# A change to a kernel

A Trainium2 kernel in raw Bass. Each change is traced through the code before it is run; then its result is given, and at the end why.

## The inputs

The reference program's inputs, by name, type and shape:

~~~text
L0_attn_x: float32 [32, 256, 128]
L0_attn_Wq: float32 [128, 128]
L0_attn_bq: float32 [128]
L0_attn_Wk: float32 [128, 128]
L0_attn_bk: float32 [128]
L0_attn_Wv: float32 [128, 128]
L0_attn_bv: float32 [128]
L0_attn_Wo: float32 [128, 128]
L0_attn_bo: float32 [128]
L0_attn_prior_lambda: float32 []
L0_ffn_gate_w: float32 [12, 128]
L0_ffn_expert_bias: float32 [12]
L0_ffn_w1: float32 [8, 256, 128]
L0_ffn_w2: float32 [8, 128, 256]
~~~

## The kernel

This version passes the check below. Parts that the changes do not touch are left out, as marked.

~~~python
from contextlib import ExitStack
import concourse.bass as bass
from concourse import mybir
F32 = mybir.dt.float32
F32R = mybir.dt.float32r
BF16 = mybir.dt.bfloat16
I32 = mybir.dt.int32
ALU = mybir.AluOpType
ACT = mybir.ActivationFunctionType
AX = mybir.AxisListType
P = 128
def wait(eng, sem, value):
    if not (isinstance(value, int) and value <= 0):
        eng.wait_ge(sem, value)
def alone(eng, waits_met):
    eng.sem_inc(waits_met, 1)
def bc(ap, axis, n):
    ap = ap.unsqueeze(axis)
    shape = list(ap.shape)
    shape[axis] = n
    return ap.broadcast_to(shape)
def build(nc, x, wq, bq, wk, bk, wv, bv, wo, bo, lam, gate, ebias, w1, w2, ident, tri, prior, out, reach):
    N, D = x.shape
    E = gate.shape[1]
    FE = w1.shape[1] // 256
    L = prior.shape[0]
    H, HD = 16, 8
    TILES = N // P
    NBATCH = N // L
    G, J = 4, 4
    KT = L // P
    QSCALE = float(HD) ** -0.5
# ... lines 33 to 51 left out
    assert reach <= L // 2 - 32
# ... lines 53 to 123 left out
    assert D == P and FE * 256 == w1.shape[1] and KT == 2 and G * J == H and E == 12 and FE == 8
    ROOM = {q: (CAP[q], NTH[q] % 2) for q in ROUTED}
    xg_all = {(n, i): nc.dram_tensor(f"xg{n}_{i}", (n * GS, 2 * D), BF16).ap() for n, i in sorted(set(ROOM.values()))}
    yg_all = {(n, i): nc.dram_tensor(f"yg{n}_{i}", (n * GS + 16, D), F32).ap() for n, i in sorted(set(ROOM.values()))}
    kq_kept = nc.dram_tensor("kq_kept", (P, 4, L), BF16).ap()
    PARTS = {room: {ROOM[3]: 2, ROOM[4]: 5}.get(room, 1) for room in ROOM.values()}
    xg = {q: xg_all[ROOM[q]] for q in ROUTED}
    yg = {q: yg_all[ROOM[q]] for q in ROUTED}
    with ExitStack() as ctx:
        def sb(name, shape, dt=F32):
            return ctx.enter_context(nc.sbuf_tensor(name, shape, dt))
        def sem(name):
            return ctx.enter_context(nc.semaphore(name))
        x_all = sb("x_all", [P, TILES * D])
        big = sb("big", [P, 2 * YB * D])
        w1_f = big[:, 0:FE * 256].rearrange("p (e f) -> p e f", f=256)
        y_back = big[:].rearrange("p (t c d) -> p t c d", c=2, d=D)
        probs = sb("probs", [P, 2, J, 2 * L])
# ... lines 142 to 149 left out
        zeros = sb("zeros", [P, 2 * D], BF16)
# ... lines 151 to 157 left out
        xn = sb("xn", [P, XB, D])
        xs = sb("xs", [P, 2, TS, 2 * D], BF16)
# ... lines 160 to 201 left out
        y_rows = sb("y_rows", [P, RY, 2, D])
        wstage = sb("wstage", [P, 4, P])
        wq_s = sb("wq_s", [P, P])
        wq_hi = sb("wq_hi", [P, P], BF16)
        wq_lo = sb("wq_lo", [P, P], BF16)
        wk_hi = sb("wk_hi", [P, P], BF16)
        wk_lo = sb("wk_lo", [P, P], BF16)
        wv_hi = sb("wv_hi", [P, P], BF16)
# ... lines 210 to 216 stand in the diff
        thirds_f = sb("thirds_f", [96, 32])
        thirds = sb("thirds", [96, 32], BF16)
        a_stats = sb("a_stats", [P, KT, 6])
        a_meanvar = sb("a_meanvar", [P, KT, 2])
        a_var_eps = sb("a_var_eps", [P, KT])
        a_rstd = sb("a_rstd", [P, KT])
        a_xn = sb("a_xn", [P, KT, D])
        a_xt_hi = sb("a_xt_hi", [P, L], BF16)
        a_xt_lo = sb("a_xt_lo", [P, L], BF16)
        kq_hi = sb("kq_hi", [P, 2, L], BF16)
        kq_lo = sb("kq_lo", [P, 2, L], BF16)
        k_op = sb("k_op", [P, 2, G, L], BF16)
        q_in = sb("q_in", [P, 2, G, L], BF16)
        q_op = sb("q_op", [P, G, L], BF16)
        v_op = sb("v_op", [P, 2, KT, H // 2, 3, 16])
        row_max = sb("row_max", [P, 2, 2, KT, J])
        max_cols = sb("max_cols", [P, 2, 2, KT, J, 32], BF16)
        ot_sb = sb("ot_sb", [P, 2, L])
        rden = sb("rden", [P, KT, H])
        o_n = sb("o_n", [P, KT, D])
        o_t = sb("o_t", [P, L])
        bias_parts = sb("bias_parts", [P, 3, D], BF16)
        three_rows = sb("three_rows", [P, P], BF16)
        banks = ctx.enter_context(nc.psum_tensor("banks", [P, 8, 512], F32))
        x_in = [sem(f"x_in{s}") for s in range(HALF)]
        consts_in, w1_in, w2_in, gate_in, attn_in = (
            sem("consts_in"), sem("w1_in"), sem("w2_in"), sem("gate_in"), sem("attn_in"))
        zero_in = {k: sem(f"zero_in{k[0]}_{k[1]}") for k in xg_all}
        out_stored = sem("out_stored")
        pool_set, dve_set, pool_split, ffn_ready, tri_ready, attn_ready, attn_pool_ready = (
            sem("pool_set"), sem("dve_set"), sem("pool_split"), sem("ffn_ready"), sem("tri_ready"), sem("attn_ready"),
# ... lines 248 to 253 stand in the diff
            "step gap_ready tanh_ready weights_ready chosen_ready ranked_done ranks_read "
            "owners_ready slots_ready zero_ready zero_added low_ready mix_ready").split()}
        C = {n: sem(f"c_{n}") for n in (
            "up_done h_ready down_done y_ready").split()}
        scattered = [sem(f"scattered{i}") for i in range(2)]
        cols_in = [sem(f"cols_in{i}") for i in range(RX // 2)]
        y_out = [sem(f"y_out{i}") for i in range(RY // 2)]
        gathered = [sem(f"gathered{t}") for t in range(YB)]
        kq_in = [sem(f"kq_in{i}") for i in range(2)]
        kq_out = sem("kq_out")
        combined, dense_added = sem("combined"), sem("dense_added")
        A = {n: sem(f"a_{n}") for n in (
            "stats_done var_ready rstd_ready rstd_step norm_step xn_ready xn_turned xt_hi_ready xt_ready "
            "kq_done kq_hi_ready kq_ready v_done v_ready "
# ... lines 268 to 273 left out
        def tile_cols(t, n=1):
            return x_all[:, bass.ds(t * D, n * D)]
        block = ctx.enter_context(nc.Block())
        @block.sync
        def _(sp):
            x_tiles = x.rearrange("(n p) d -> p n d", p=P)
            xv = x_all[:].rearrange("p (n d) -> p n d", d=D)
            def load_x(q):
                t0, nt = SEG[q]
                sp.dma_start(xv[:, t0:t0 + nt, :], x_tiles[:, t0:t0 + nt, :]).then_inc(x_in[q], 16)
            def clear(n, i, part=0):
                rows = xg_all[n, i].rearrange("(n p) c -> p n c", p=P)
                k = 2 * n // PARTS[n, i]
                sp.dma_start(rows[:, part * k:part * k + k, :], bc(zeros[:], 1, k)).then_inc(zero_in[n, i], 16)
                if part:
                    return
                sp.dma_start(yg_all[n, i][n * GS:n * GS + 16, :], zeros[0:16, :].bitcast(F32)).then_inc(zero_in[n, i], 16)
            load_x(0)
            sp.dma_start(ident_f[:], ident).then_inc(consts_in, 16)
            sp.dma_start(tri_f[:], tri).then_inc(consts_in, 16)
            sp.dma_start(gate_t[:], gate).then_inc(gate_in, 16)
            sp.dma_start(ebias_b[:], ebias.broadcast_to([P, E])).then_inc(gate_in, 16)
            load_x(1)
            sp.dma_start(big[:, 0:FE * 256], w1).then_inc(w1_in, 16)
            sp.dma_start(w_all[:].bitcast(F32).rearrange("p (e f) -> p e f", e=FE)[:, :, 256:512],
                         w2.rearrange("p (e f) -> p e f", e=FE)).then_inc(w2_in, 16)
            for n, w in enumerate((wq, wk, wv, wo)):
# ... lines 301 to 307 stand in the diff
                sp.dma_start(band[32 * r:32 * r + 32, :],
                             prior[L // 2 - 32:L // 2, L // 2 - 32 - reach:L // 2 + reach]).then_inc(attn_in, 16)
            load_x(2)
            sp.wait_ge(pool_set, 1)
            clear(*ROOM[0])
            clear(*ROOM[2])
            def load_cols(q, g):
                pair = (EB[q] + g) // 2
                both = min(2, groups[q] - g)
                if g == 0:
                    sp.wait_ge(scattered[NTH[q] % 2], landed(q))
                if pair >= RX // 2:
                    sp.wait_ge(C["up_done"], LAST[pair - RX // 2])
                sp.dma_start_transpose(x_cols[:, pair % (RX // 2), :, 0:both * GS],
                                       xg[q][g * GS:(g + both) * GS, :]).then_inc(cols_in[pair % (RX // 2)], 16)
            def store_y(q, g):
                m = EB[q] + g
                both = min(2, groups[q] - g)
                if g == 0:
                    used = [i for i in ROUTED if i < q and ROOM[i] == ROOM[q]]
                    wait(sp, combined, TE[used[-1]] if used else 0)
                wait(sp, C["y_ready"], GB[q] + g + both)
                rows = yg[q][g * GS:(g + both) * GS, :]
                sp.dma_start(rows.rearrange("(a p j) d -> p a (j d)", a=both, p=P),
                             y_rows[:, m % RY:m % RY + both].rearrange("p a j d -> p a (j d)")
                             ).then_inc(y_out[m // 2 % (RY // 2)], 16)
            def store_out(q):
                t0, nt = SEG[q]
                if q in DENSE:
                    sp.wait_ge(dense_added, DE[q])
                else:
                    sp.wait_ge(combined, TE[q])
                sp.dma_start(out_tiles[:, t0:t0 + nt, :], xv[:, t0:t0 + nt, :]).then_inc(out_stored, 16)
# ... lines 341 to 354 left out
            def keep_rows(b):
                sp.wait_ge(A["kq_hi_ready"], b + 1)
                sp.wait_ge(A["kq_ready"], b + 1)
                wait(sp, kq_in[(b - 1) % 2], 96 * ((b - 1) // 2 + 1))
                for part, rows in enumerate((kq_hi, kq_lo)):
                    sp.dma_start(kq_kept[:, 2 * part:2 * part + 2, :], rows[:]).then_inc(kq_out, 16)
            def operand_row(b, i):
                if i == 0:
                    sp.wait_ge(kq_out, 32 * (b + 1))
                    wait(sp, A["shift_ready"], 2 * (b - 1))
                if i == 3:
                    wait(sp, A["st_done"], 16 * (b - 1))
                dst, which, part = ((q_in, 0, (0, 1, 0)), (k_op, 1, (0, 0, 1)))[i // 3]
                sp.dma_start(
# ... lines 369 to 374 left out
            for b in range(-1, NBATCH - 2):
# ... lines 376 to 388 left out
            experts(5, RX, NBATCH - 1)
# ... lines 390 to 396 left out
            sp.wait_ge(out_stored, 16 * (NSEG - HALF))
        U, Y, GR, GD, TF = (0, 1), (2, 3), 4, 5, 7
        ST, MX, PV, M = (0, 1), (2, 3, 4), 5, (6, 7)
        RB, RK = 6, 0
        @block.tensor
        def _(pe):
            def turn_tokens(q, k):
# ... lines 404 to 407 left out
                for t in range(t1 - t0):
                    mm = pe.transpose(banks[:, TF, bass.ts(t, P)], xn[:, (OFF[q] + t0 + t) % XB, :], ident_f[:])
                mm.then_inc(R["xn_turned"], 1)
            def gate_logits(q, k):
# ... lines 412 to 415 left out
                if q == 7:
                    pe.wait_ge(A["ot_ready"], NBATCH)
                t0, t1 = chunk(q, k)
                for t in range(t1 - t0):
                    mm = pe.matmul(banks[:, GD if q in DENSE else GR, bass.ts(t0 + t, E)], xt_f[:, m % 2, bass.ts(t, P)], gate_t[:],
                                   start=True, stop=True)
                mm.then_inc(R["gate_done"], 1)
            def count_ranks(q):
# ... lines 424 to 427 left out
                pe.matmul(banks[:, RB, RK:RK + nt * E], tri_h[:], chosen[:, 0:nt * E], start=True, stop=False,
                          skip_group_check=True)
                for k in range(1, nt + 1):
                    mm = pe.matmul(banks[:, RB, RK + k * E:RK + (nt + 1) * E], ones_h[:],
# ... lines 432 to 454 left out
            def up(q, g, e):
# ... lines 456 to 459 left out
                hi, lo = (x_cols[:, m // 2 % (RX // 2), part, bass.ts(m % 2, GS)] for part in range(2))
                first_layer(n, hi, lo, e)
            def first_layer(n, hi, lo, e):
                for c in range(2):
                    o = banks[:, U[n % 2], bass.ts(c, GS)]
                    w_hi = w_all[:, bass.ds(e + c * P, P)]
                    w_lo = w_all[:, bass.ds(e + 256 + c * P, P)]
# ... lines 467 to 470 left out
            def dense_up(q, g):
# ... lines 472 to 475 left out
                first_layer(n, xd_hi[:, bass.ts(g // FE, GS)], xd_lo[:, bass.ts(g // FE, GS)], g % FE * WE)
# ... lines 477 to 486 left out
            def down(q, g, e):
# ... lines 488 to 492 left out
                for c in range(2):
                    w = w_all[:, bass.ds(e + 512 + 2 * c * P, 2 * P)].bitcast(F32)
                    for j in range(2):
                        o = banks[:, Y[m // 2 % 2], bass.ts(2 * (m % 2) + j, P)]
                        mm = pe.matmul(o, h_f[:, n % 4, bass.ds(c * GS + j * P, P)], w, start=c == 0 and j == 0,
# ... lines 498 to 502 left out
            def experts(q, nxt=None, b=None, held=None):
# ... lines 504 to 507 left out
                for g in range(ng + 2):
# ... lines 509 to 515 left out
                        down(q, g - 2, held.pop(g - 2))
                    for what, i in at.get(g, ()):
                        if what == "turn":
                            turn_tokens(nxt, i)
                        if what == "gate":
                            gate_logits(nxt, i)
                        if what == "ranks":
                            count_ranks(nxt)
# ... lines 524 to 529 stand in the diff
                        project(0)
                    if q == 0 and g == 8:
                        pe.wait_ge(R["xtf_ready"], K0[3])
                        values(0)
                    if q == 0 and g == 15:
                        turn_tokens_of(1)
                    if q == 0 and g == 17:
                        project(1)
            def banks_left(b):
                pe.wait_ge(A["max_done"], 16 * b + 10 if b < NBATCH else 16 * b)
                wait(pe, A["ot_ready"], b - 1)
                wait(pe, A["shift_ready"], 2 * b + 1 if b < NBATCH else 2 * b)
# ... lines 542 to 550 left out
            def turn_tokens_of(b):
# ... lines 552 to 554 left out
                for t in range(KT):
                    mm = pe.transpose(banks[:, M[0], bass.ts(t, P)], a_xn[:, t, :], ident_f[:])
                mm.then_inc(A["xn_turned"], 1)
            def project(b):
                wait(pe, A["xt_ready"], b + 1)
                for which, w_hi, w_lo in ((0, wq_hi, wq_lo), (1, wk_hi, wk_lo)):
                    o = banks[:, M[0], bass.ts(which, L)]
                    pe.matmul(o, w_hi[:], a_xt_hi[:], start=True, stop=False)
                    pe.matmul(o, w_hi[:], a_xt_lo[:], start=False, stop=False)
                    pe.matmul(o.rearrange("p (t c) -> p t c", t=KT), bias_parts[:, which, :], bc(three_rows[:], 1, KT),
                              start=False, stop=False)
                    mm = pe.matmul(o, w_lo[:], a_xt_hi[:], start=False, stop=True)
                mm.then_inc(A["kq_done"], 1)
            def values(b):
# ... lines 569 to 575 stand in the diff
                mm.then_inc(A["v_done"], 1)
            def raw_half(rb, par, v, k):
                gp, qt, j = raw_tile(v)
                r, g = 32 * j, 2 * gp + k
                return pe.matmul(banks[:, MX[(16 * rb + v) % 3], bass.ts(k, L)],
                                 q_in[r:r + 32, par, g, bass.ts(qt, P)], k_op[r:r + 32, par, g, :],
                                 start=k == 0, stop=True, skip_group_check=True)
            def score_half(b, par, u, k):
                gp, kt, j = u // 8, u % 8 // 4, u % 4
                r, g = 32 * j, 2 * gp + k
                return pe.matmul(banks[:, ST[u % 2], bass.ts(k, L)], k_op[r:r + 32, par, g, bass.ts(kt, P)],
# ... lines 587 to 602 left out
            def add_band(bank, tile, r):
                i = 4 * tile + r
                c0, c1 = max(0, 32 * i - reach), min(L, 32 * i + 32 + reach)
                first = c0 - 32 * i + reach
                return pe.matmul(banks[32 * r:32 * r + 32, bank, :].rearrange("p (k c) -> p k c", k=2)[:, :, c0:c1],
                                 thirds[:], bc(band_parts[:, first:first + c1 - c0], 1, 2),
# ... lines 609 to 619 left out
            def weighted(b, par, w):
                gp, kt, k = w // 4, w % 4 // 2, w % 2
                wait(pe, A["exp_done"], 16 * b + 4 * (w // 2) + 4)
                if w == 0:
                    wait(pe, A["v_ready"], b + 1)
                    wait(pe, A["ot_ready"], b)
                for j in range(J):
                    v = v_op[:, par, kt, J * k + j].rearrange("p s c -> p (s c)")[:, bass.ds(16 * gp, 32)]
                    mm = pe.matmul(banks[32 * j:32 * j + 32, PV, bass.ts(k, L)], v,
                                   probs[:, w // 2 % 2, j, bass.ts(k, L)],
                                   start=w == 0, stop=gp == 1 and kt == 1, skip_group_check=True)
                mm.then_inc(A["pv_done"], 1)
            def turn_cols(b, par, gp):
                wait(pe, A["cols_ready"], 2 * b + gp + 1)
                o = banks[:, M[1], :].bitcast(BF16)
                for k in range(2):
                    for qt in range(KT):
                        mm = pe.transpose(o[:, bass.ts(2 * k + qt, P)],
                                          max_cols[:, gp, k, qt].rearrange("p j c -> p (j c)"), ident_h[:])
                mm.then_inc(A["cols_turned"], 1)
            def turn(b, par, ahead=True, main=True, behind=True, then=None, held=None):
                nxt = 1 - par
                for s in range(8):
                    rb, rpar, v = (b, par, 2 * s + 10) if s < 3 else (b + 1, nxt, 2 * s - 6)
                    raws = main if s < 3 else ahead
# ... lines 645 to 647 left out
                    if raws:
                        prior_to_raws(rb, v)
                    if s == 7 and then:
                        pe.wait_ge(A["exp_done"], 16 * b + 15 + GB[then] % 2)
                        up(then, 0, held[0])
                    if s == 0:
                        if behind:
                            weighted(b - 1, nxt, 6)
# ... lines 656 to 672 stand in the diff
                    if s == 4:
                        if main:
# ... lines 675 to 680 stand in the diff
                                for k in range(2):
                                    mm = pe.transpose(banks[:, M[1], bass.ts(2 * qt + k, P)],
                                                      ot_sb[:, k, bass.ts(qt, P)], ident_f[:])
                            mm.then_inc(A["ot_turned"], 1)
                    if s == 5:
                        if main:
                            weighted(b, par, 3)
                        if behind:
                            wait(pe, A["o_ready"], b)
                            for t in range(KT):
                                mm = pe.transpose(banks[:, M[1], bass.ts(t, P)], o_n[:, t, :], ident_f[:])
                            mm.then_inc(A["on_turned"], 1)
                    if s == 6:
                        if main:
                            weighted(b, par, 4)
                        if behind:
                            wait(pe, A["o_ready2"], b)
                            wait(pe, A["kq_ready"], min(b + 3, NBATCH))
                            wait(pe, A["x_added"], b - 1)
                            for t in range(KT):
                                o = banks[:, M[0], bass.ts(t, P)]
                                pe.matmul(o, three_rows[:], bias_parts[:, 2, :], start=True, stop=False)
                                mm = pe.matmul(o, o_t[:, bass.ts(t, P)], wstage[:, 3, :], start=False, stop=True)
                            mm.then_inc(A["proj_done"], 1)
                    if s == 7:
                        if ahead:
                            wait(pe, A["o_ready2"], b)
                            wait(pe, A["v_ready"], b + 2)
# ... lines 709 to 724 left out
            for b in range(1, NBATCH):
# ... lines 726 to 731 left out
                turn(b, b % 2, ahead=b < NBATCH - 1, then=then, held=held)
            turn(NBATCH, 0, ahead=False, main=False)
# ... lines 734 to 736 left out
        def _(act):
            def token_cols(q, k):
# ... lines 739 to 745 left out
                turned = banks[:, TF, 0:(t1 - t0) * P]
                if q not in DENSE:
                    act.activation(xt_f[:, m % 2, 0:(t1 - t0) * P], turned, ACT.Copy).then_inc(R["xtf_ready"], 1)
# ... lines 749 to 751 left out
                act.activation(xt_f[:, m % 2, 0:(t1 - t0) * P], turned, ACT.Copy)
                act.activation(xd_hi[:, t0 * P:t1 * P], turned, ACT.Copy).then_inc(R["xtf_ready"], 1)
# ... lines 754 to 765 left out
            def add_zero_expert(q, t):
                wait(act, R["zero_ready"], q + 1)
# ... lines 768 to 772 left out
            def silu(q, g):
# ... lines 774 to 776 left out
                u, f = banks[:, U[n % 2], :], h_f[:, n % 4, :]
# ... lines 778 to 791 left out
            def take_y(q, g):
# ... lines 793 to 800 left out
                act.activation(y_rows[:, first % RY:first % RY + both].rearrange("p a j d -> p (a j d)"),
                               banks[:, Y[m // 2 % 2], 0:both * GS], ACT.Copy).then_inc(C["y_ready"], both)
            def experts(q, nxt=None, zero=()):
                ng = groups[q]
                at = plan(nxt)
                for g in range(ng + 2):
# ... lines 807 to 812 left out
                        take_y(q, g - 2)
                    for what, i in at.get(g, ()):
                        if what == "turn":
                            token_cols(nxt, i)
                        if what == "weigh":
                            weigh(nxt)
                    if q == 0 and g == 4:
                        token_cols_of(0)
# ... lines 821 to 826 stand in the diff
                        high_part(1)
            wv4 = w_all[:].rearrange("p (e c) -> p e c", c=WE)
            def high_weights():
                act.wait_ge(w1_in, 16)
                act.activation(wv4[:, :, 0:256], w1_f, ACT.Copy).then_inc(high_ready, 1)
            route(0)
            def token_cols_of(b):
# ... lines 834 to 839 stand in the diff
                act.activation(kq_hi[:].rearrange("p w c -> p (w c)"), banks[:, M[0], :],
                               ACT.Copy).then_inc(A["kq_hi_ready"], 1)
            def turn(b, par, ahead=True, main=True, behind=True, zero=None):
                for s in range(8):
                    if s == 2 and behind:
                        wait(act, A["pv_done"], 8 * b)
                        wait(act, A["ot_turned"], b - 1)
                        act.activation(ot_sb[:].rearrange("p k c -> p (k c)"),
                                       banks[:, PV, :], ACT.Copy).then_inc(A["ot_ready"], 1)
                    for u in (2 * s, 2 * s + 1):
                        if main:
                            four = u // 4
                            wait(act, A["st_done"], 16 * b + u + 1)
                            wait(act, A["pv_done"], 8 * b + 2 * four - 2)
                            act.activation(probs[:, four % 2, u % 4, :], banks[:, ST[u % 2], :],
                                           ACT.Exp).then_inc(A["exp_done"], 1)
                    if zero:
# ... lines 857 to 862 stand in the diff
                        high_part(b + 2)
                    if s == 5 and behind:
                        wait(act, A["on_turned"], b)
                        wait(act, A["proj_done"], b - 1)
                        act.activation(o_t[:], banks[:, M[1], 0:L], ACT.Copy).then_inc(A["o_ready2"], 1)
            dense_experts(1, [(0, t) for t in range(tiles[0])])
            route(2)
            experts(0)
            turn(-1, 1, main=False, behind=False, zero=ZERO[-1])
            turn(0, 0, behind=False)
            for b in range(1, NBATCH):
                if b in PHASES:
                    experts(*PHASES[b])
                turn(b, b % 2, ahead=b < NBATCH - 1, zero=ZERO.get(b))
            turn(NBATCH, 0, ahead=False, main=False)
# ... lines 878 to 880 left out
        def _(pool):
# ... lines 882 to 894 left out
            pool.memset(v_op[:], 0.0).then_inc(pool_set, 1)
            pool.wait_ge(pool_set, 3)
            pool.memset(v_op[:, :, :, :, 0:3:2, HD:HD + 1], 1.0)
            def token_root(q, h):
                pool.wait_ge(R["aggr_done"], H0[q] + h + 1)
                half = slice(OFF[q] + 8 * h, OFF[q] + min(8 * h + 8, SEG[q][1]))
                pool.tensor_scalar(var_eps[:, half], meanvar[:, half, 1], EPS, 1.0, ALU.add,
# ... lines 902 to 911 left out
            def scatter_rows(q, t0, t1, paced=None):
# ... lines 913 to 918 left out
                for t in range(t0, t1):
                    for c in range(2):
                        pace(paced, c)
                        pool.indirect_dma_start(
                            xg[q], bass.IndirectOffsetOnAxis(slots[:, q % 4, c, t:t + 1], 0),
                            xs[:, NTH[q] % 2, t, :], None, bounds_check=CAP[q] * GS - 1,
                            oob_is_err=False).then_inc(scattered[NTH[q] % 2], 16)
            def gather_rows(q, t0, t1, paced=None):
# ... lines 927 to 930 left out
                for t in range(t0, t1):
                    for c in range(2):
                        pace(paced, c)
                        i = (TB[q] + t) % YB
                        pool.indirect_dma_start(
                            y_back[:, i, c, :], None, yg[q],
                            bass.IndirectOffsetOnAxis(slots[:, q % 4, c, t:t + 1], 0)).then_inc(gathered[i], 16)
            def attention_constants():
# ... lines 939 to 946 left out
                pool.wait_ge(attn_in, 192)
                done(pool.tensor_scalar(wq_s[:], wstage[:, 0, :], QSCALE, 1.0, ALU.mult, ALU.mult))
                split(wq_hi[:], wq_lo[:], wq_s[:])
                split(wk_hi[:], wk_lo[:], wstage[:, 1, :])
                split(wv_hi[:], wv_lo[:], wstage[:, 2, :]).then_inc(attn_pool_ready, 1)
            def root(S, b, n, ve, rs, mv):
                wait(pool, S["var_ready"], b + 1)
                alone(pool, waits_met)
                pool.tensor_scalar(ve[:], mv[:, :, 1], EPS, 1.0, ALU.add, ALU.mult).then_inc(S["rstd_step"], 1)
# ... lines 956 to 958 left out
            def norm_apply(S, b, tile0, n, mv, rs, dst):
                wait(pool, S["var_ready"], b + 1)
                wait(pool, S["xn_turned"], b)
                pool.tensor_tensor(dst[:], tile_cols(tile0, n).rearrange("p (t d) -> p t d", d=D),
                                   bc(mv[:, :, 0], 2, D), ALU.subtract).then_inc(S["norm_step"], 1)
                wait(pool, S["norm_step"], b + 1)
                wait(pool, S["rstd_ready"], b + 1)
                pool.tensor_tensor(dst[:], dst[:], bc(rs[:], 2, D), ALU.mult).then_inc(S["xn_ready"], 1)
            def batch_norm(b):
                if b >= KT + 1:
                    pool.wait_ge(A["cols_ready"], 2 * (b - 2) + 1)
                root(A, b, KT, a_var_eps, a_rstd, a_meanvar)
                norm_apply(A, b, KT * b, KT, a_meanvar, a_rstd, a_xn)
            def spread(rows, q, t0, t1, b, steps, first=0):
                n = 2 * (t1 - t0)
                normed = b + (first > 5)
                for t in range(t0, t1):
                    at = [first + (2 * (t - t0) + c) * steps // n for c in range(2)]
                    if normed * 8 + 6 <= b * 8 + at[0] and normed + 3 < NBATCH:
# ... lines 978 to 982 left out
                if normed * 8 + 6 <= b * 8 + first + steps and normed + 3 < NBATCH:
# ... lines 984 to 1055 left out
        def _(dve):
# ... lines 1057 to 1078 left out
            def token_stats(q, k):
# ... lines 1080 to 1082 left out
                if k == 0 and q >= HALF:
                    dve.wait_ge(A["x_added"], (t0 + SEG[q][1]) // KT)
# ... lines 1085 to 1101 left out
            def token_split(q, k):
# ... lines 1103 to 1107 left out
                dve.tensor_copy(xs[:, NTH[q] % 2, four, 0:D], xn[:, r0:r0 + t1 - t0, :]).then_inc(R["hi_done"], 1)
                dve.wait_ge(R["hi_done"], KB[q] + k + 1)
                dve.tensor_tensor(xs[:, NTH[q] % 2, four, D:2 * D], xn[:, r0:r0 + t1 - t0, :], xs[:, NTH[q] % 2, four, 0:D],
# ... lines 1111 to 1114 left out
            def best_expert(q):
                nt = SEG[q][1]
                dve.wait_ge(R["gate_done"], K0[q + 1])
                link(dve.tensor_tensor(logits[:, 0:nt], banks[:, GD if q in DENSE else GR, 0:nt * E].rearrange("p (t e) -> p t e", e=E),
                                       bc(ebias_b[:], 1, nt), ALU.add))
                link(dve.tensor_reduce(top0[:, 0:nt], logits[:, 0:nt], AX.X, ALU.max))
                link(dve.tensor_tensor(eq[:, 0:nt], logits[:, 0:nt], bc(top0[:, 0:nt], 2, E), ALU.is_equal))
            def best_once(q):
                nt = SEG[q][1]
                link(dve.tensor_tensor(ranked[:, 0:nt], eq[:, 0:nt], bc(rank[:], 1, nt), ALU.mult))
                link(dve.tensor_reduce(first0[:, 0:nt], ranked[:, 0:nt], AX.X, ALU.max))
                link(dve.tensor_tensor(hot0[:, 0:nt], bc(rank[:], 1, nt), bc(first0[:, 0:nt], 2, E), ALU.is_equal))
# ... lines 1127 to 1129 left out
            def next_expert(q):
                nt = SEG[q][1]
                link(dve.scalar_tensor_tensor(masked[:, 0:nt], hot0[:, 0:nt], LOWEST, logits[:, 0:nt], ALU.mult, ALU.add))
# ... lines 1133 to 1135 left out
            def next_once(q):
                nt = SEG[q][1]
                link(dve.tensor_tensor(eq[:, 0:nt], masked[:, 0:nt], bc(top1[:, 0:nt], 2, E), ALU.is_equal))
                link(dve.tensor_tensor(ranked[:, 0:nt], eq[:, 0:nt], bc(rank[:], 1, nt), ALU.mult))
                link(dve.tensor_reduce(first1[:, 0:nt], ranked[:, 0:nt], AX.X, ALU.max))
                link(dve.tensor_tensor(hot1[:, 0:nt], bc(rank[:], 1, nt), bc(first1[:, 0:nt], 2, E), ALU.is_equal))
# ... lines 1142 to 1144 left out
                dve.tensor_tensor(chosen[:, 0:nt * E].rearrange("p (t e) -> p t e", e=E), hot0[:, 0:nt], hot1[:, 0:nt],
                                  ALU.add).then_inc(R["chosen_ready"], 1)
# ... lines 1147 to 1149 left out
            def weights(q):
                nt = SEG[q][1]
                dve.wait_ge(R["tanh_ready"], q + 1)
                dve.tensor_scalar(wts[:, q % 4, 0, 0:nt], tanh_gap[:, 0:nt], 0.25, 0.25, ALU.mult, ALU.add)
                dve.tensor_scalar(wts[:, q % 4, 1, 0:nt], tanh_gap[:, 0:nt], -0.25, 0.25, ALU.mult,
                                  ALU.add).then_inc(R["weights_ready"], 1)
# ... lines 1156 to 1159 left out
                link(dve.tensor_tensor(w_zero[:, 0:nt], z0[:, 0:nt], z1[:, 0:nt], ALU.add))
                wait(dve, R["zero_added"], ZE[q - 2] if q >= 2 else 0)
                link(dve.tensor_tensor(z_gain[:, 0:nt], w_zero[:, 0:nt], rstd[:, OFF[q]:OFF[q] + nt], ALU.mult))
                dve.tensor_scalar(z_scale[:, q % 2, 0:nt], z_gain[:, 0:nt], 1.0, None, ALU.add)
                dve.scalar_tensor_tensor(z_bias[:, q % 2, 0:nt], z_gain[:, 0:nt], -1.0, meanvar[:, OFF[q]:OFF[q] + nt, 0], ALU.mult,
                                         ALU.mult).then_inc(R["zero_ready"], 1)
            def expert_bases(q):
                nt = SEG[q][1]
                dve.wait_ge(R["ranked_done"], NTH[q] + 1)
                counts = banks[:, RB, RK + nt * E:RK + nt * E + FE]
                link(dve.tensor_scalar(n_shift[:], counts, 1.0 / GS, (GS - 1.0) / GS - 0.5 + 0.5 / GS,
                                       ALU.mult, ALU.add))
                link(dve.tensor_scalar(n_round[:], n_shift[:], MAGIC, None, ALU.add))
                link(dve.tensor_scalar(scan0[:, 4:], n_round[:], -MAGIC, float(GS), ALU.add, ALU.mult))
                link(dve.tensor_tensor(scan1[:, 4:], scan0[:, 4:], scan0[:, 3:3 + FE], ALU.add))
                link(dve.tensor_tensor(scan2[:, 4:], scan1[:, 4:], scan1[:, 2:2 + FE], ALU.add))
                link(dve.tensor_tensor(ends[:], scan2[:, 4:], scan2[:, 0:FE], ALU.add))
                dve.tensor_tensor(past[:], bc(first_slot[0:1, :], 2, FE), bc(ends[0:1, :], 1, NG), ALU.is_ge)
                link(dve.tensor_tensor(base[:, 0:FE], ends[:], scan0[:, 4:], ALU.subtract))
            def slot_owners(q):
                link(dve.tensor_reduce(owner_f[:], past[:], AX.X, ALU.add))
# ... lines 1181 to 1183 left out
                dve.tensor_tensor(slot_e[:, 0:nt], banks[:, RB, RK:RK + nt * E].rearrange("p (t e) -> p t e", e=E),
                                  bc(base[:], 1, nt), ALU.add).then_inc(R["ranks_read"], 1)
            def slot_picks(q):
# ... lines 1187 to 1190 left out
                dve.tensor_reduce(slot0[:, 0:nt], pick0[:, 0:nt], AX.X, ALU.add)
                link(dve.tensor_reduce(slot1[:, 0:nt], pick1[:, 0:nt], AX.X, ALU.add))
# ... lines 1193 to 1226 left out
            def mixture(q):
                nt = tiles[q]
                dve.tensor_tensor(pick0[:, 0:nt], hot0[:, 0:nt], bc(wts[:, q % 4, 0, 0:nt], 2, E), ALU.mult)
                link(dve.tensor_tensor(pick1[:, 0:nt], hot1[:, 0:nt], bc(wts[:, q % 4, 1, 0:nt], 2, E), ALU.mult))
                dve.tensor_tensor(mix[:, 0:nt], pick0[:, 0:nt], pick1[:, 0:nt], ALU.add).then_inc(R["mix_ready"], 1)
                dve.wait_ge(R["mix_ready"], DENSE.index(q) + 1)
            def dense_sums(q, g):
# ... lines 1234 to 1238 left out
                for i in range(2):
                    for j in range(2):
                        t = g // FE * 2 + j
                        xt = tile_cols(SEG[q][0] + t)
                        y = dve.scalar_tensor_tensor(xt, banks[:, Y[m // 2 % 2], bass.ts(2 * i + j, P)],
                                                     mix[:, t, (g + i) % FE:(g + i) % FE + 1], xt, ALU.mult, ALU.add)
# ... lines 1245 to 1259 left out
            def combine(q, t):
# ... lines 1261 to 1264 left out
                link(dve.scalar_tensor_tensor(xt, y_back[:, n % YB, 0, :], wts[:, q % 4, 0, t:t + 1], xt,
                                              ALU.mult, ALU.add))
                dve.scalar_tensor_tensor(xt, y_back[:, n % YB, 1, :], wts[:, q % 4, 1, t:t + 1], xt,
                                         ALU.mult, ALU.add).then_inc(combined, 1)
            def experts(q, nxt=None):
# ... lines 1270 to 1273 left out
                for g in range(max(ng, *at, 0) + 1):
                    for what, i in at.get(g, ()):
# ... lines 1276 to 1295 left out
                        if what == "bases":
                            expert_bases(nxt)
                        if what == "slots" and not fine:
                            token_slots(nxt)
                        if what == "slots" and fine:
                            (slot_owners, slot_picks)[i](nxt)
                        if what == "low":
                            dense_low(nxt, i)
# ... lines 1304 to 1310 stand in the diff
                        token_low(0)
# ... lines 1312 to 1321 stand in the diff
                        low_part_of(1)
                    if q == 6 and g in between:
                        combine(5, between.index(g))
                    if q == 6 and g < 2:
                        combine(4, 24 + 2 * g)
                        combine(4, 25 + 2 * g)
                    if q == 5 and 3 <= g < 27 and g % 2 == 1:
                        combine(4, (g - 3) // 2)
# ... lines 1330 to 1332 left out
                ins.then_inc(dve_set, 1)
                dve.wait_ge(dve_set, n[0])
            def key_constants():
                iv = ident_f[:].rearrange("p (j c) -> p j c", c=32)
                done(dve.tensor_reduce(k_rows[:, 0:1], iv[:, :, 3:8:4], AX.XY, ALU.add))
                dve.tensor_copy(k_op[:].rearrange("p b g c -> p (b g c)"),
                                k_rows[:, 0:1].broadcast_to([P, 2 * G * L]))
            def bias_constants():
# ... lines 1341 to 1346 stand in the diff
                    dve.memset(three_rows[r:r + 1, :], 1.0)
                done(dve.tensor_tensor(bias_rows[:], bias_rows[:], bias_parts[:], ALU.subtract))
                dve.tensor_copy(bias_parts[32:33], bias_rows[32:33])
                done(dve.tensor_copy(bias_parts[64:65], bias_rows[64:65]))
                dve.tensor_tensor(bias_parts[64:65], bias_rows[64:65], bias_parts[64:65],
                                  ALU.subtract).then_inc(bias_ready, 1)
            def band_constants():
                done(dve.tensor_scalar(band[:], band[:], lam_b[0:96, 0:1], None, ALU.mult))
# ... lines 1355 to 1365 left out
            def batch_stats(b):
                norm_stats(A, b, KT * b, KT, a_stats, a_meanvar)
            def batch_moments(b):
                norm_moments(A, b, KT, a_stats, a_meanvar)
            def maxima(b, v):
# ... lines 1371 to 1374 left out
                dve.tensor_reduce(row_max[:, gp, :, qt, j], banks[:, MX[(16 * b + v) % 3], :].rearrange("p (k c) -> p k c", k=2),
# ... lines 1376 to 1382 left out
                dve.tensor_scalar(hi, rm, -1.0, None, ALU.mult).then_inc(A["max_step"], 1)
                wait(dve, A["max_step"], 2 * b + gp + 1)
                dve.scalar_tensor_tensor(lo, rm, -1.0, hi, ALU.mult, ALU.subtract).then_inc(A["cols_ready"], 1)
            def merge(b, par, gp):
                wait(dve, A["cols_turned"], 2 * b + gp + 1)
                dve.wait_ge(kq_in[par], 96 * (b // 2 + 1))
                wait(dve, A["st_done"], 16 * b - 8 + 8 * gp)
                two = slice(2 * gp, 2 * gp + 2)
# ... lines 1391 to 1402 stand in the diff
            def low_part_of(b):
                wait(dve, A["kq_hi_ready"], b + 1)
                dve.tensor_tensor(kq_lo[:].rearrange("p w c -> p (w c)"), banks[:, M[0], :],
                                  kq_hi[:].rearrange("p w c -> p (w c)"), ALU.subtract).then_inc(A["kq_ready"], 1)
            def turn(b, par, ahead=True, main=True, behind=True):
                nxt = 1 - par
                for s in range(8):
                    rb, v = (b, 2 * s + 10) if s < 3 else (b + 1, 2 * s - 6)
                    raws = main if s < 3 else ahead
                    if raws:
                        maxima(rb, v)
                    if s == 4 and 0 <= b < NBATCH - 2:
                        low_part_of(b + 2)
                    if s == 6 and 3 <= b + 3 < NBATCH:
                        batch_moments(b + 3)
                    if s == 3 and main:
                        merge(b, par, 1)
                    if s == 7 and ahead:
                        merge(b + 1, nxt, 0)
                    if raws:
                        maxima(rb, v + 1)
                    if s == 2 and main:
# ... lines 1425 to 1432 stand in the diff
                        ov = banks[:, M[1], :].rearrange("p (q h c) -> p q h c", q=KT, c=16)
                        dve.reciprocal(rden[:], ov[:, :, :, HD]).then_inc(A["rden_step"], 1)
                        wait(dve, A["rden_step"], b)
                        dve.tensor_tensor(o_n[:].rearrange("p q (h d) -> p q h d", d=HD), ov[:, :, :, 0:HD],
                                          bc(rden[:], 3, HD), ALU.mult).then_inc(A["o_ready"], 1)
                    if s == 5 and 3 <= b + 3 < NBATCH:
                        batch_stats(b + 3)
                    if s == 0 and b == 0:
# ... lines 1441 to 1444 left out
                    if s == 6 and ahead:
                        columns(b + 1, 0)
                    if s == 7 and behind:
                        wait(dve, A["proj_done"], b)
                        wait(dve, A["x_added"], b - 1)
                        xt = tile_cols(KT * (b - 1), KT)
                        dve.tensor_tensor(xt, banks[:, M[0], 0:KT * D], xt,
                                          ALU.add).then_inc(A["x_added"], 1)
# ... lines 1453 to 1479 left out
            for b in range(1, NBATCH):
                if b in PHASES:
                    experts(*PHASES[b])
                turn(b, b % 2, ahead=b < NBATCH - 1)
            turn(NBATCH, 0, ahead=False, main=False)
# ... lines 1485 to 1488 left out
def kernel(**inputs):
# ... lines 1490 to 1492 left out
    def f32(name):
        return np.asarray(inputs[name])
    x = f32("L0_attn_x")
    B, L, D = x.shape
    w1, w2 = f32("L0_ffn_w1"), f32("L0_ffn_w2")
    FE, F, _ = w1.shape
    def in_pairs(w, axis):
        rest = w.shape[1 - axis]
        heads = (2, 8, 8) + (rest,) if axis == 0 else (rest,) + (2, 8, 8)
        return np.swapaxes(w.reshape(heads), axis, axis + 1).reshape(w.shape)
    pos = np.arange(L, dtype=np.float32)
    dist = np.abs(pos[:, None] - pos[None, :])
    prior = np.zeros_like(dist)
    for period, weight, sigma in ((1.0, 0.8, 0.5), (30.0, 0.4, 2.0)):
        prior = prior + np.float32(weight) * np.exp(-(dist - np.float32(period)) ** 2 / np.float32(2.0 * sigma ** 2))
    arrays = {
# ... lines 1509 to 1515 stand in the diff
        "ebias": f32("L0_ffn_expert_bias").reshape(1, -1),
        "w1": w1.transpose(2, 0, 1).reshape(D, FE * F),
        "w2": w2.transpose(0, 2, 1).reshape(FE * F // 128, 128, D).transpose(1, 0, 2).reshape(128, -1),
        "ident": np.eye(128, dtype=np.float32),
        "tri": np.triu(np.ones((128, 128), dtype=np.float32), 1),
        "prior": prior.astype(np.float32),
    }
    arrays = {k: np.ascontiguousarray(v) for k, v in arrays.items()}
# ... lines 1524 to 1526 left out
    out = nc.dram_tensor("out", (B * L, D), F32, kind="ExternalOutput").ap()
# ... lines 1528 to 1530 left out
    return r.results[0]["out"].reshape(B, L, D)
~~~

## The check

Each version is built for the chip and then run in the instruction-level simulator with its race detector on. The run must end, and the outputs must be finite and agree with the reference within bounds. A version can fail by a data race, a semaphore race, a deadlock, NaN or inf, wrong values, a read of memory that it has not written, or a refusal by the build. The simulator fills memory that was never written with NaN and refuses most reads of bytes that still belong to an earlier tile.

## Change 1, to the kernel above

~~~diff
--- before.py
+++ after.py
@@ -210,7 +210,8 @@
         wv_lo = sb("wv_lo", [P, P], BF16)
         bias_rows = sb("bias_rows", [P, 3, D])
         k_rows = sb("k_rows", [P, 2])
-        bv_b = sb("bv_b", [P, D])
+        bv_col = sb("bv_col", [P, 1])
+        bv_cols = sb("bv_cols", [P, P])
         lam_b = sb("lam_b", [P, 1])
         band = sb("band", [96, WIDE])
         band_parts = sb("band_parts", [96, WIDE], BF16)
@@ -248,6 +249,7 @@
             sem("attn_pool_ready"))
         high_ready = sem("high_ready")
         bias_ready = sem("bias_ready")
+        bv_ready, bv_through = sem("bv_ready"), sem("bv_through")
         waits_met = sem("waits_met")
         R = {n: sem(f"r_{n}") for n in (
             "stats_done aggr_done eps_added rstd_done xn_ready xn_turned xtf_ready gate_done hi_done split_done "
@@ -301,7 +303,7 @@
                 sp.dma_start(wstage[:, n, :], w).then_inc(attn_in, 16)
             sp.dma_start(bias_rows[:, 0, :], bq.broadcast_to([P, D])).then_inc(attn_in, 16)
             sp.dma_start(bias_rows[:, 1, :], bk.broadcast_to([P, D])).then_inc(attn_in, 16)
-            sp.dma_start(bv_b[:], bv.broadcast_to([P, D])).then_inc(attn_in, 16)
+            sp.dma_start(bv_col[:], bv).then_inc(attn_in, 16)
             sp.dma_start(bias_rows[:, 2, :], bo.broadcast_to([P, D])).then_inc(attn_in, 16)
             sp.dma_start(lam_b[:], lam.broadcast_to([P, 1])).then_inc(attn_in, 16)
             for r in range(3):
@@ -524,6 +526,9 @@
                     if q == 0 and g == 4:
                         pe.wait_ge(R["ranks_read"], NTH[2] + 1)
                         turn_tokens_of(0)
+                        pe.wait_ge(bv_ready, 1)
+                        pe.matmul(banks[:, M[0], L:L + P], bv_cols[:], wstage[:, 3, :], start=True,
+                                  stop=True).then_inc(bv_through, 1)
                     if q == 0 and g == 6:
                         pe.wait_ge(attn_pool_ready, 1)
                         pe.wait_ge(bias_ready, 1)
@@ -569,7 +574,7 @@
                 wait(pe, A["xt_ready"], b + 1)
                 wait(pe, A["shift_ready"], 2 * b - 1)
                 for t in range(KT):
-                    o = banks[:, M[1], bass.ts(t, P)]
+                    o = banks[:, M[1], bass.ts(KT + t, P)]
                     pe.matmul(o, a_xt_hi[:, bass.ts(t, P)], wv_hi[:], start=True, stop=False)
                     pe.matmul(o, a_xt_hi[:, bass.ts(t, P)], wv_lo[:], start=False, stop=False)
                     mm = pe.matmul(o, a_xt_lo[:, bass.ts(t, P)], wv_hi[:], start=False, stop=True)
@@ -656,17 +661,16 @@
                     if s == 1:
                         if behind:
                             weighted(b - 1, nxt, 7)
-                        if ahead and b >= 0:
-                            values(b + 1)
                     if s == 2:
                         if main:
                             weighted(b, par, 0)
+                        if ahead and b >= 0:
+                            values(b + 1)
                         if 0 <= b < NBATCH - 2:
                             turn_tokens_of(b + 2)
                     if s == 3:
                         if main:
                             weighted(b, par, 1)
-                            wait(pe, A["v_ready"], min(b + 2, NBATCH))
                             turn_cols(b, par, 1)
                         if 0 <= b < NBATCH - 2:
                             project(b + 2)
@@ -675,6 +679,7 @@
                             weighted(b, par, 2)
                         if behind:
                             wait(pe, A["ot_ready"], b)
+                            wait(pe, A["v_ready"], min(b + 2, NBATCH))
                             wait(pe, A["o_ready2"], b - 1)
                             wait(pe, A["shift_ready"], 2 * b + 2 if main else 2 * b)
                             for qt in range(KT):
@@ -821,6 +826,8 @@
                     if q == 0 and g == 6:
                         act.wait_ge(attn_ready, 1)
                         high_part(0)
+                    if q == 0 and g == 9:
+                        take_values(0)
                     if q == 0 and g == 15:
                         token_cols_of(1)
                     if q == 0 and g == 17:
@@ -834,6 +841,11 @@
                 wait(act, A["xn_turned"], b + 1)
                 wait(act, A["v_done"], b)
                 act.activation(a_xt_hi[:], banks[:, M[0], 0:L], ACT.Copy).then_inc(A["xt_hi_ready"], 1)
+            def take_values(b):
+                wait(act, A["v_done"], b + 1)
+                act.activation(v_op[:, b % 2, :, :, 0:3:2, 0:HD],
+                               banks[:, M[1], KT * D:2 * KT * D].rearrange("p (t h s d) -> p t h s d", t=KT, s=2, d=HD),
+                               ACT.Copy).then_inc(A["v_ready"], 1)
             def high_part(b):
                 wait(act, A["kq_done"], b + 1)
                 wait(act, kq_out, 32 * b)
@@ -857,6 +869,8 @@
                         q, t0, t1 = zero
                         for t in range(t0 + s * (t1 - t0) // 8, t0 + (s + 1) * (t1 - t0) // 8):
                             add_zero_expert(q, t)
+                    if s == 2 and ahead and b >= 0:
+                        take_values(b + 1)
                     if s == 2 and 0 <= b < NBATCH - 2:
                         token_cols_of(b + 2)
                     if s == 3 and 0 <= b < NBATCH - 2:
@@ -1304,7 +1318,7 @@
                         if what == "mix":
                             mixture(nxt)
                     if q == 0 and g == 1:
-                        bias_constants()
+                        dve.tensor_copy(bv_cols[:], bv_col[:].broadcast_to([P, P])).then_inc(bv_ready, 1)
                     if q == 0 and g == 2:
                         band_constants()
                     if q == 0 and g == 5:
@@ -1312,10 +1326,9 @@
                     if q == 0 and g == 7:
                         low_part_of(0)
                     if q == 0 and g == 4:
+                        bias_constants()
                         batch_stats(1)
                         batch_moments(1)
-                    if q == 0 and g == 9:
-                        take_values(0)
                     if q == 0 and g == 16:
                         token_low(1)
                     if q == 0 and g == 18:
@@ -1341,6 +1354,8 @@
                 done(dve.tensor_reduce(thirds_f[:], ident_f[0:96, :].rearrange("p (j c) -> p c j", c=32), AX.X, ALU.add))
                 dve.tensor_copy(thirds[:], thirds_f[:])
                 dve.memset(three_rows[:], 0.0)
+                dve.wait_ge(bv_through, 1)
+                dve.tensor_tensor(bias_rows[:, 2, :], banks[:, M[0], L:L + P], bias_rows[:, 2, :], ALU.add)
                 done(dve.tensor_scalar(bias_rows[:, 0, :], bias_rows[:, 0, :], QSCALE, None, ALU.mult))
                 done(dve.tensor_copy(bias_parts[:], bias_rows[:]))
                 for r in range(0, 96, 32):
@@ -1391,12 +1406,6 @@
                 dve.tensor_tensor(q_op[:, two, :].rearrange("p g c -> p (g c)"),
                                   banks[:, M[1], :].bitcast(BF16)[:, 0:2 * L],
                                   q_in[:, par, two, :].rearrange("p g c -> p (g c)"), ALU.add).then_inc(A["shift_ready"], 1)
-            def take_values(b):
-                wait(dve, A["v_done"], b + 1)
-                dve.tensor_tensor(v_op[:, b % 2, :, :, 0:3:2, 0:HD],
-                                  banks[:, M[1], 0:KT * D].rearrange("p (t h s d) -> p t h s d", t=KT, s=2, d=HD),
-                                  bc(bv_b[:].rearrange("p (h s d) -> p h s d", s=2, d=HD), 1, KT),
-                                  ALU.add).then_inc(A["v_ready"], 1)
             def token_low(b):
                 wait(dve, A["xt_hi_ready"], b + 1)
                 dve.tensor_tensor(a_xt_lo[:], banks[:, M[0], 0:L], a_xt_hi[:], ALU.subtract).then_inc(A["xt_ready"], 1)
@@ -1425,8 +1434,6 @@
                         columns(b, 1)
                     if s == 2 and 0 <= b < NBATCH - 2:
                         token_low(b + 2)
-                    if s == 1 and ahead and b >= 0:
-                        take_values(b + 1)
                     if s == 4 and behind:
                         wait(dve, A["ot_turned"], b)
                         wait(dve, A["on_turned"], b - 1)
@@ -1509,7 +1516,7 @@
         "x": x.reshape(B * L, D),
         "wq": f32("L0_attn_Wq").T, "bq": f32("L0_attn_bq").reshape(1, D),
         "wk": f32("L0_attn_Wk").T, "bk": f32("L0_attn_bk").reshape(1, D),
-        "wv": in_pairs(f32("L0_attn_Wv").T, 1), "bv": in_pairs(f32("L0_attn_bv").reshape(1, D), 1),
+        "wv": in_pairs(f32("L0_attn_Wv").T, 1), "bv": in_pairs(f32("L0_attn_bv").reshape(D, 1), 0),
         "wo": in_pairs(f32("L0_attn_Wo").T, 0), "bo": f32("L0_attn_bo").reshape(1, D),
         "lam": f32("L0_attn_prior_lambda").reshape(1, 1),
         "gate": f32("L0_ffn_gate_w").T,
~~~

### Trace

**Step 1. The diff, in order.**
- Allocation: `bv_b [P, D]` becomes `bv_col [P, 1]` and `bv_cols [P, P]`, so 512 B per partition become 516 B.
- Two new semaphores, `bv_ready` and `bv_through`.
- SP: one load fills `bv_col`, still +16 on `attn_in`.
- PE, q 0, g 4: a matmul of `bv_cols` and `wstage[:, 3, :]` into bank M[0] = 6, columns 256:384, follows `turn_tokens_of(0)`.
- `values`: bank M[1] = 7, columns 256:512 instead of 0:256.
- PE `turn`: `values(b + 1)` goes from s 1 to s 2. The `v_ready` wait goes from s 3 to s 4, under `behind`.
- ACT: gains `take_values`, at g 9 and at s 2.
- DVE: the `bv_cols` copy is at g 1, `bias_constants` is at g 4, and both `take_values` calls go.
- DVE `bias_constants`: waits `bv_through`, then adds bank 6 columns 256:384 into `bias_rows[:, 2, :]`.
- Host: `bv` becomes a column in pair order.

**Step 2. Is the arithmetic the same?** Attention output is sum(p·v)/sum(p). A constant added to v therefore adds bv to `o_n`, then bv @ Wo to the projection. The matmul gives out[m, n] = sum over k of `bv_cols[k, m]` · wo[k, n], and every column of `bv_cols` is bv. `in_pairs(..., 0)` orders bv like the rows of wo. The row sum lands in `bias_rows[:, 2, :]`, the output bias. The algebra holds.

**Step 3. Are the matmul inputs loaded?** There are 4 weight loads, bq, bk, bv, bo, lam and 3 band loads: 12 × 16 = 192, as Pool waits. No DVE wait for `attn_in` is printed. The old `bias_constants`, whose opening lines are all visible, read `bias_rows` at the same g 1 place without its own wait, so any such wait lies in omitted lines. PE waits `bv_ready`, which follows the copy. Nothing printed shows a missing load.

**Step 4. DVE reads and rewrites.** The add has no increment. The next instruction is `done(...)` on row 0, then `bias_parts` is copied from all rows. The PSUM page calls VectorE's queue strict FIFO, and the later instruction's completion is waited for before the copy. The second operand of the add is SBUF, so there is one PSUM tensor input, which is legal. All are fp32. The move to g 4 still precedes PE's `bias_ready` wait at g 6, and `project(0)` overwrites bank 6 only after that.

**Step 5. Can g 4 lock up?** DVE waits `bv_through`; PE sends it after `turn_tokens_of(0)` and `bv_ready`. `bv_ready` came from DVE g 1. The `ranks_read` count for segment 2 comes from DVE's `choices(2)`, ahead of `experts(0)`. Batch 0's statistics are not in the printed g 1 to g 4 calls, and their place is omitted; batch 1's come after. No printed cycle appears.

**Step 6. What orders bank 6 at g 4?** PE's stream is: two transposes into columns 0:256, `.then_inc(A["xn_turned"], 1)`, wait `bv_ready` (long met), matmul into columns 256:384. ACT at g 4 runs `token_cols_of(0)`: `wait(act, A["xn_turned"], 1)`, `wait(act, A["v_done"], 0)`, which is empty, then a read of `banks[:, M[0], 0:L]`. The full body is visible. ACT never waits for `bv_through`, and PE never waits for `xt_hi_ready` before the new matmul. So PE writes bank 6 as ACT reads bank 6, on all 128 partitions, with no edge between them. The bytes are disjoint, but the Trainium skill's PSUM page says that a TensorE write and a ScalarE read of one bank and quadrant collide even at disjoint columns, and returns wrong data to the reader.

**Step 7. The second reader.** After `bv_through`, DVE reads bank 6 columns 256:384. ACT's read of columns 0:256 is ordered with this read by nothing either; the first DVE wait on `xt_hi_ready` is in `token_low(0)` at g 5. Two readers on different engines count as a collision by the same page. Formerly bank 6 had transpose, ACT read, DVE read, one after another.

**Step 8. Bank 7 in the turns.** Take b = 1. PE s 2 runs `values(2)` into columns 256:512 and increments `v_done` to 3. ACT s 2 reads those columns in `take_values(2)`, bringing `v_ready` to 3. PE s 3 runs `turn_cols(1, 1, 1)`: bf16 columns 0:512, fp32 columns 0:256, same bank. It waits `cols_ready` 4 from DVE. The removed `v_ready` 3 wait would have put ACT's read first; `weighted(1, 1, 1)` needs only `exp_done` 20, met by exponentials before the take. Then `merge` reads bank 7 on DVE after `cols_turned`, and it too has no edge to ACT's read. The moved wait at s 4 comes after both. This repeats for b = 0 through the last batch with `ahead`.

**Step 9. The other data around `take_values`.** `v_op[:, (b+1)%2]` was last read by `weighted(b - 1, nxt, 7)` in s 1, ahead of `values` on PE; matmuls complete in order, so `v_done` covers it. `a_xt_hi` is rewritten after ACT's `v_done` b + 2. `a_xt_lo` is rewritten after `xt_hi_ready`, which follows that. Pool's zeroing of `v_op` precedes `attn_pool_ready`, on which PE waited before `values(0)`. For b = 0 the s 4 wait is skipped, but s 7 has `v_ready` 2 before its work. ACT's s 2 wait needs `values` at PE s 2, which needs `exp_done` 16b + 4, met at s 1; no cycle is seen.

**Step 10. `has_written`.** The new matmul has `start=True` and clears bank 6's bits, but the transposes are complete groups. In bank 7, two `values` groups each finish before the next opens. No partial sum is lost.

**Step 11. Weighing.** Values, waits and operand forms hold up in printed code. What stands out is PSUM sharing by column where safety goes by bank and quadrant: first bank 6 at g 4 (PE write against ACT read, then DVE read against ACT read), then bank 7 in the turns. The doubt is whether the detector compares banks or only bytes, since every pair found has disjoint columns. As the check counts a bank conflict as a data race, the forecast is a race first met in bank 6.

Verdict before the run: it fails with a data race (chance of passing: 40 in 100).

### Result

The version failed with a data race.

~~~text
PsumBankConflict: PSUM bank conflict (core 0): Activation READ(banks) and the earlier PE WRITE(banks) both use PSUM bank 6, partitions 0-31, and nothing orders them: the earlier instruction is PE instruction #323 and engine Activation is only synchronized with PE instructions through #322.
Prior Instruction I-1469 :  PE Matmult wait:S[bv_ready]>=1 out=[dt.float32@banks_set+3328:[[4096, 128], [1, 128]]] in=[dt.float32@wstage_set+384:[[512, 128], [1, 128]], dt.float32@bv_cols_set:[[128, 128], [1, 128]]] start_tensor_calc=True stop_tensor_calc=True tile_size=(128, 128) tile_position=(0, 0)  update:S[bv_through]++1
Current Instruction I-21356 : ACT Activation wait:S[a_xn_turned]>=1 out=[dt.bfloat16@a_xt_hi_set:[[256, 128], [1, 256]]] in=[dt.float32@banks_set+3072:[[4096, 128], [1, 256]], 0, 1, 0] func=ActivationFunctionType.Copy  update:S[a_xt_hi_ready]++1
~~~

## Trying a fix

Steps 6 and 7 found this: PE instruction #323, the `bv_through` matmul, writes bank 6 while the Activation is ordered only through #322. PE needs `xt_hi_ready` 1 first, which also orders the DVE read. Step 8's bank 7 slip needs `v_ready` before `turn_cols` again.

~~~diff
--- before.py
+++ after.py
@@ -528,4 +528,5 @@
                         turn_tokens_of(0)
                         pe.wait_ge(bv_ready, 1)
+                        pe.wait_ge(A["xt_hi_ready"], 1)
                         pe.matmul(banks[:, M[0], L:L + P], bv_cols[:], wstage[:, 3, :], start=True,
                                   stop=True).then_inc(bv_through, 1)
@@ -672,4 +673,5 @@
                         if main:
                             weighted(b, par, 1)
+                            wait(pe, A["v_ready"], min(b + 2, NBATCH))
                             turn_cols(b, par, 1)
                         if 0 <= b < NBATCH - 2:
@@ -680,5 +682,4 @@
                         if behind:
                             wait(pe, A["ot_ready"], b)
-                            wait(pe, A["v_ready"], min(b + 2, NBATCH))
                             wait(pe, A["o_ready2"], b - 1)
                             wait(pe, A["shift_ready"], 2 * b + 2 if main else 2 * b)
~~~

ACT's batch 0 read now precedes the bank 6 matmul, and `bv_through` carries that order to DVE. In the turns `v_ready` b + 2 puts ACT's bank 7 read before `turn_cols` and so before `merge`. New waits could lock up: ACT at g 4 needs only the transposes already issued, and at s 2 scores that PE likely issued before s 3. Left-out waits and a hidden further bank conflict remain the main risk. Chance of passing: 80 in 100.

The patched version passed the check.

The run confirms that both waits let the check pass without a deadlock; the patched version was not run on a chip. It cures the bank 6 fault and keeps the change, giving up the overlap of the new matmul with ACT's read. The bank 7 hunk was not tested alone, so it is not proven. "scores that PE likely issued before s 3" guessed at left-out lines. No further place to mend shows in print.

## Why change 1 failed

The deciding rule is in the message and in the Trainium skill's PSUM page: two engines on one bank and quadrant must be ordered, whatever the columns. Before the change the printed code has PE put nothing into bank 6 between `turn_tokens_of(0)` and `project(0)`, and project waits for `xt_ready` 1, which follows both readers.

On a chip the fault can do harm if the accesses overlap: the page reports `PSUM_COLLISION`, status 1004 and wrong data for the reader. That overlap on this kernel is not run.

The trace in hindsight. The forecast was right. Step 6 decided it, with the exact pair. Step 8 is false in part: "it too has no edge to ACT's read", said to hold for every batch. For 0 <= b < NBATCH - 2, DVE's `token_low(b + 2)` at s 2 waits `xt_hi_ready` b + 3, which in-order ACT raises after `take_values(b + 1)`; `merge(b, par, 1)` follows at s 3. Only b = NBATCH - 2 lacks that edge in the printed code.

Step 8's claim about PE `turn_cols` also rests on left-out waits, so it is likely, not shown; no run met it. The patched version restores `wait(pe, A["v_ready"], min(b + 2, NBATCH))` before `turn_cols`, which supplies that order in any case. Step 3's `attn_in` order and step 5's lock-up check lean on omitted lines. The result settles step 11's doubt: the checker compares banks.

To carry over. When a matmul is added after the increment that releases a PSUM bank to another engine, check that reader against the new write by bank and quadrant, not by columns. When a reader moves to another engine, check the waits that ordered the bank's next writer.
